# A change to a kernel

A Trainium2 kernel in raw Bass. Each change is traced through the code before it is run; then its result is given, and at the end why.

## The inputs

The reference program's inputs, by name, type and shape:

~~~text
L0_attn_x: float32 [16, 512, 128]
L0_attn_Wq: float32 [128, 128]
L0_attn_Wk: float32 [128, 128]
L0_attn_Wv: float32 [128, 128]
L0_attn_Wproj: float32 [128, 128]
L0_attn_lambda_q1: float32 [4]
L0_attn_lambda_k1: float32 [4]
L0_attn_lambda_q2: float32 [4]
L0_attn_lambda_k2: float32 [4]
L0_ffn_ln1_w: float32 [128]
L0_ffn_ln2_w: float32 [128]
L0_ffn_Wq: float32 [128, 128]
L0_ffn_Wk: float32 [128, 32]
L0_ffn_Wv: float32 [128, 32]
L0_ffn_Wo: float32 [128, 128]
L0_ffn_Wr: float32 [128, 8]
L0_ffn_Wg: float32 [8, 128, 256]
L0_ffn_Wu: float32 [8, 128, 256]
L0_ffn_Wd: float32 [8, 256, 128]
L1_attn_Wq: float32 [8, 128, 128]
L1_attn_bq: float32 [8, 128]
L1_attn_Wk: float32 [8, 128, 128]
L1_attn_bk: float32 [8, 128]
L1_attn_Wv: float32 [8, 128, 128]
L1_attn_bv: float32 [8, 128]
L1_attn_Wo: float32 [8, 128, 128]
L1_attn_bo: float32 [8, 128]
L1_attn_ln1_s: float32 [8, 128]
L1_attn_ln1_b: float32 [8, 128]
L1_attn_W1: float32 [8, 128, 512]
L1_attn_b1: float32 [8, 512]
L1_attn_W2: float32 [8, 512, 128]
L1_attn_b2: float32 [8, 128]
L1_attn_ln2_s: float32 [8, 128]
L1_attn_ln2_b: float32 [8, 128]
L1_ffn_fast_b: float32 [16, 16]
L1_ffn_w_fc: float32 [512, 128]
L1_ffn_w_proj: float32 [128, 512]
L1_ffn_u: float32 [512, 16]
L1_ffn_v: float32 [16, 128]
L1_ffn_gate: float32 []
~~~

## The kernel

This version passes the check below. Parts that the changes do not touch are left out, as marked.

~~~python
from contextlib import ExitStack
import concourse.bass as bass
from concourse import mybir
F32 = mybir.dt.float32
BF16 = mybir.dt.bfloat16
F32R = mybir.dt.float32r
ALU = mybir.AluOpType
ACT = mybir.ActivationFunctionType
AX = mybir.AxisListType
P = 128
SEQ = 512
NT = SEQ // P
# ... lines 13 to 21 left out
E = 8
REGION = 16 * SEQ + SEQ
TILES = 39
# ... lines 25 to 31 stand in the diff
def tile_of(T, b, t):
    return T[:, ds(NT * b + t, 1), :].rearrange("p a d -> p (a d)")
def grouped_attention(nc, C, XT, H, R, NB):
# ... lines 35 to 47 left out
    with ExitStack() as ctx:
        def sb(name, shape, dt=F32):
            return ctx.enter_context(nc.sbuf_tensor("ga_" + name, shape, dt))
        def sem(name):
            own.append(nc.alloc_semaphore(name="ga_" + name))
            return own[-1]
# ... lines 54 to 89 left out
        blank = sb("blank", [P, ROW])
# ... lines 91 to 93 left out
        rows = sb("rows", [P, 2, NT, ROW])
        hT = sb("hT", [P, SEQ])
        logit = sb("logit", [P, NT, E])
        top = sb("top", [P, NT, 8])
        topi = sb("topi", [P, NT, 8], mybir.dt.uint32)
        topf = sb("topf", [P, 2, NT])
        one = sb("one", [P, 2, NT, E])
        sel = sb("sel", [P, NT, E], BF16)
# ... lines 102 to 107 stand in the diff
        plan = flat[:, TILES * E:TILES * E + 2 * TILES].rearrange("p (i k) -> p i k", i=2)
        first_row, steps, tile_no, upto = (
            vecs[:, 0:8], vecs[:, 8:24], vecs[:, 24:24 + TILES], vecs[:, 24 + TILES:88 + TILES])
        xs = R["xs"]
# ... lines 112 to 114 left out
        S = ctx.enter_context(nc.psum_tensor("ga_S", [P, 6, 512], F32))
# ... lines 116 to 162 left out
        y_ready = sem("y_ready")
# ... lines 164 to 169 left out
        row_ready = sem("row_ready")
# ... lines 171 to 174 left out
        sel_ready = sem("sel_ready")
        ranks_filled = sem("ranks_filled")
# ... lines 177 to 183 stand in the diff
        padded = sem("padded")
        def exists(c):
            return 0 <= c < NB
# ... lines 187 to 192 left out
        def pe_program(pe):
# ... lines 194 to 250 left out
            def turn_y(p):
                bank_free()
                pe.wait_ge(y_ready, p + 1)
# ... lines 254 to 265 left out
            def turn_h(r):
                bank_free()
                pe.wait_ge(row_ready, r + 1)
                for t in range(NT):
                    last = pe.transpose(M[:, t * P:(t + 1) * P], rows[:, r % 2, t, 0:P],
# ... lines 271 to 297 left out
            def mask(banks, turned):
                for half in range(2):
                    for i in range(2):
                        r = slice(64 * i, 64 * i + 64)
                        pe.matmul(banks[:, i, :].rearrange("p (a n) -> p a n", a=NT)[
                                      :, :, 64 * half:64 * half + 64],
                                  C["half_masks"][r, turned, half, :],
                                  C["identb"][r, r].unsqueeze(1).to_broadcast([64, NT, 64]),
# ... lines 306 to 433 left out
        def act_program(act):
            def copy_xT(c):
# ... lines 436 to 438 left out
                act.activation(xnT[:, :], M[:, :], ACT.Copy).then_inc(xT_copied, 1)
            def copy_v(c):
# ... lines 441 to 443 left out
                act.activation(V[:, c % BUF, :, :, 0:VD].rearrange("p t h d -> p (t h) d"),
                               M[:, 0:P].rearrange("p (a d) -> p a d", d=VD), ACT.Copy
                               ).then_inc(v_taken, 1)
            def copy_sum(c):
# ... lines 448 to 450 left out
                act.activation(restK[:, :], M[0:KV * HD, :], ACT.Copy).then_inc(sum_copied, 1)
            def copy_max(c):
# ... lines 453 to 457 left out
                act.activation(mT[:, :], Mb[0:48, 0:SEQ], ACT.Copy).then_inc(mT_copied, 1)
            def copy_o(b, g):
# ... lines 460 to 463 left out
                act.activation(oT[:, :], O[:, :], ACT.Copy).then_inc(o_copied, 1)
            def copy_yT(p):
                act.wait_ge(yT_filled, p + 1)
                act.activation(yT[:, :], M[:, :], ACT.Copy).then_inc(yT_copied, 1)
            def squares(p):
                act.wait_ge(clipped, p + 1)
                if p:
                    act.wait_ge(row_ready, p)
                for t in range(NT):
                    last = act.activation(junk[:, t, :], tile_of(H, p, t), ACT.Square,
                                          accum_out=ss[:, t:t + 1])
                last.then_inc(squared, 1)
            def copy_h(r):
# ... lines 477 to 479 left out
                act.activation(hT[:, :], M[:, :], ACT.Copy).then_inc(h_copied, 1)
            def exponentials(n, part):
# ... lines 482 to 488 left out
                if part == 0:
                    act.activation(pt[:, 0:16, :].rearrange("p (a b) q -> p a b q", b=4)[:, :, 0, :],
                                   blocks(0, 0, 4), ACT.Exp, scale=SCALE)
                    last = act.activation(
                        pt[:, 7:19, :].rearrange("p (a b) q -> p a b q", b=3)[:, :, 0, :],
                        blocks(1, 0, 4), ACT.Exp, scale=SCALE)
                elif part == 1:
                    for i, at in ((0, 1), (1, 17)):
                        act.activation(pt[:, at:at + 3, :], blocks(i, 0, 3), ACT.Exp, scale=SCALE)
                    last = act.activation(pt[:, 9:12:2, :], s[:, :, 3 * P:4 * P], ACT.Exp, scale=SCALE)
                else:
                    last = act.activation(
# ... lines 501 to 506 stand in the diff
                p, c, c2, c3, r = b - 1, b + 1, b + 2, b + 3, b - 2
                for s in range(8):
# ... lines 509 to 524 left out
                    if attending:
                        exponentials(n, 1)
                    if s == 0 and exists(c2):
# ... lines 528 to 533 stand in the diff
                        copy_xT(c3)
                    if attending:
# ... lines 536 to 543 stand in the diff
                if c == 1:
                    pool.wait_ge(xn_ready, 1)
                pool.tensor_tensor(rstd[:, 0, :], mv[:, :, 1], C["ln_eps"][:, :], ALU.add)
                pool.drain()
                pool.tensor_tensor(rstd[:, 0, :], rstd[:, 0, :], C["half"][:, 0:NT], ALU.pow)
# ... lines 549 to 555 left out
                pool.tensor_tensor(rstd[:, 1, :], rstd[:, 1, :], C["half"][:, 0:NT], ALU.pow)
# ... lines 557 to 560 left out
            def normalise(c):
                if c:
                    pool.wait_ge(xT_filled, c)
                for t in range(NT):
                    last = pool.tensor_scalar(xn[:, t, :], tile_of(XT, c, t), mv[:, t, 0:1],
                                              rstd[:, 2, t:t + 1], ALU.subtract, ALU.mult)
                last.then_inc(xn_ready, 1)
            def residual(c):
                for t in range(NT):
                    last = pool.tensor_scalar(tile_of(H, c, t), tile_of(XT, c, t), mv[:, t, 0:1],
                                              rstd[:, 0, t:t + 1], ALU.subtract, ALU.mult)
# ... lines 572 to 575 left out
            def third_q(c):
                pool.wait_ge(q_two, c + 1)
                pool.tensor_tensor(partsQ[:, 2, :], rotB[:, :], partsQ[:, 1, :], ALU.subtract
                                   ).then_inc(q_split, 1)
            def third_k(c):
                pool.wait_ge(k_two, c + 1)
                pool.tensor_tensor(partsK[:, 2, :], restK[:, :], partsK[:, 1, :], ALU.subtract
                                   ).then_inc(k_split, 1)
            def clip(p):
                pool.wait_ge(sum_done, p + 1)
                h = H[:, 4 * p:4 * p + 4, :]
                pool.tensor_scalar(h, h, 100.0, -100.0, ALU.min, ALU.max).then_inc(clipped, 1)
            def make_rows(p):
# ... lines 589 to 591 left out
                pool.tensor_tensor(ss[:, :], ss[:, :], C["half"][:, 0:NT], ALU.pow)
                pool.drain()
                if p >= 2:
                    pool.wait_ge(h_turned, p - 1)
                    pool.wait_ge(scattered[p % 2], 16 * 2 * NT * (p // 2))
                pool.tensor_scalar(rows[:, p % 2, :, P], token[:, :], float(SEQ * p), None, ALU.add)
# ... lines 598 to 606 stand in the diff
                    pool.wait_ge(second_rows, 1)
                elif tiles[0] == 0:
# ... lines 609 to 620 stand in the diff
            for b in range(-3, NB + 2):
                p, c2, c3, r = b - 1, b + 2, b + 3, b - 2
                for s in range(8):
# ... lines 624 to 631 left out
                    if s == 5 and 1 <= c3 < NB:
                        residual(c3)
                    if s == 5 and exists(p):
# ... lines 635 to 640 stand in the diff
                pool.wait_ge(scattered[half], 16 * 2 * NT * (NB // 2))
        def dve_program(v):
            def measure(c):
# ... lines 644 to 651 left out
            def centre(c):
# ... lines 653 to 655 left out
                for t in range(NT):
                    last = v.tensor_scalar(xn[:, t, :], tile_of(XT, c, t), mv[:, t, 0:1],
                                           rstd[:, 2, t:t + 1], ALU.subtract, ALU.mult)
# ... lines 659 to 671 left out
            def split_k(c):
# ... lines 673 to 677 left out
                v.tensor_tensor(restK[:, :], restK[:, :], partsK[:, 0, :], ALU.subtract)
                v.drain()
                v.tensor_copy(partsK[:, 1, :], restK[:, :]).then_inc(k_two, 1)
            def split_q(c):
# ... lines 682 to 686 left out
                v.tensor_tensor(rotB[:, :], rotA[:, :], partsQ[:, 0, :], ALU.subtract)
# ... lines 688 to 719 left out
            def combine(b, g):
                v.wait_ge(o_turned, 4 * b + g + 1)
                o = M[:, :].rearrange("p (a d) -> p a d", d=32)
                v.reciprocal(rsum[:, :], o[:, :, VD])
# ... lines 724 to 727 left out
                shares = rsum[:, :].rearrange("p (t c) -> p t c", t=NT).unsqueeze(3)
                last = v.tensor_tensor(lanes, o[:, :, 0:VD].rearrange("p (t c) d -> p t c d", t=NT),
                                       shares.to_broadcast([P, NT, 4, VD]), ALU.mult)
                last.then_inc(o_used, 1)
                if g == 3:
                    v.wait_ge(o_used, 4 * b + 4)
                    v.sem_inc(y_ready, 1)
            def add_out(p):
                v.wait_ge(proj_filled, p + 1)
                v.wait_ge(h_ready, p + 1)
                h = H[:, 4 * p:4 * p + 4, :]
                v.tensor_tensor(h, M[:, :].rearrange("p (t d) -> p t d", t=NT), h, ALU.add
                                ).then_inc(sum_done, 1)
            def choose(r):
# ... lines 742 to 745 left out
                for t in range(NT):
                    v.max(top[:, t, :], logit[:, t, :])
# ... lines 748 to 755 stand in the diff
                v.tensor_tensor(one[:, :, :, :].rearrange("p j t e -> p (j t) e"),
                                C["iota8"][:, :].unsqueeze(1).to_broadcast([P, 2 * NT, E]),
                                topf[:, :, :].rearrange("p j t -> p (j t)").unsqueeze(2
                                ).to_broadcast([P, 2 * NT, E]), ALU.is_equal)
# ... lines 760 to 762 left out
            def place(r):
                v.wait_ge(ranks_filled, r + 1)
                v.tensor_tensor(pos[:, :, :], M[:, 0:NT * E].rearrange("p (t e) -> p t e", t=NT),
                                run[:, :].unsqueeze(1).to_broadcast([P, NT, E]), ALU.add)
# ... lines 767 to 774 left out
                if r >= 2:
                    v.wait_ge(scattered[r % 2], 16 * 2 * NT * (r // 2))
                v.tensor_copy(R["slot"][:, r % 2, :, :], slotf[:, :, :]).then_inc(slots_ready, 1)
            def make_plan():
# ... lines 779 to 782 left out
                v.tensor_copy(R["pads"][:, :], run[:, :]).then_inc(pads_ready, 1)
                v.wait_ge(row_ready, NB)
                v.wait_ge(h_turned, NB - 1)
# ... lines 786 to 791 stand in the diff
                v.drain()
                v.tensor_tensor(over[:, 0:16, :].rearrange("p k e -> p e k"),
                                n.unsqueeze(2).to_broadcast([P, E, 16]),
                                steps.unsqueeze(1).to_broadcast([P, E, 16]), ALU.is_gt)
# ... lines 796 to 798 left out
                v.tensor_tensor(over[:, 0:E, :], tiles.unsqueeze(1).to_broadcast([P, E, E]),
# ... lines 800 to 803 left out
                v.tensor_tensor(over[:, :, :], below.unsqueeze(1).to_broadcast([P, TILES, E]),
                                tile_no.unsqueeze(2).to_broadcast([P, TILES, E]), ALU.is_le)
# ... lines 806 to 808 left out
                v.tensor_tensor(over[:, :, :], over[:, :, :],
                                tiles.unsqueeze(1).to_broadcast([P, TILES, E]), ALU.mult)
# ... lines 811 to 813 left out
                v.tensor_tensor(plan[:, 0, :], tile_no, plan[:, 0, :], ALU.subtract)
# ... lines 815 to 818 left out
                                       in1=plan[:, 0, :], op0=ALU.mult, op1=ALU.add)
                v.drain()
# ... lines 821 to 842 stand in the diff
            v.tensor_scalar(wk[:, :], wk[:, :], lnw[:, 0:1], None, ALU.mult)
            v.tensor_scalar(wv[:, :], wv[:, :], lnw[:, 0:1], None, ALU.mult).then_inc(w_scaled, 1)
# ... lines 845 to 849 left out
            for b in range(-3, NB + 2):
# ... lines 851 to 894 left out
                if b == -2:
                    for m in range(AHEAD - 7):
# ... lines 897 to 903 stand in the diff
                if c >= 2:
                    sp.wait_ge(q_loaded, 32 * (c - 1))
                sp.dma_start(stq[c % 2, :, 0:3, :], partsQ[:, 0:1, :].to_broadcast([P, 3, SEQ])
                             ).then_inc(q_stored, 16)
                sp.dma_start(stq[c % 2, :, 3:5, :], partsQ[:, 1:2, :].to_broadcast([P, 2, SEQ])
# ... lines 909 to 955 left out
            for e in range(2):
                sp.dma_start(kT[64 * e + KR:64 * e + KR + 3, :, :, :].rearrange("p c g n -> p (c g) n"),
                             mT[0:3, :].unsqueeze(1).to_broadcast([3, BUF * KV, SEQ])
                             ).then_inc(ones_loaded, 16)
            sp.wait_ge(zeroed, 1)
            for k in range(SPARE):
                sp.dma_start(rows_of(xs, E * REGION + SEQ * k),
                             blank[:, :].unsqueeze(1).to_broadcast([P, NT, ROW])).then_inc(padded, 16)
# ... lines 964 to 974 left out
            for e in range(E):
                row = sp.value_load(R["pads"][0:1, e:e + 1], min_val=0, max_val=E * REGION)
                sp.dma_start(rows_of(xs, row), blank[:, :].unsqueeze(1).to_broadcast([P, NT, ROW])
# ... lines 978 to 988 left out
def diff_attention(nc, C, XT, NB):
# ... lines 990 to 998 left out
    with ExitStack() as ctx:
        def sb(name, shape, dt=F32):
            return ctx.enter_context(nc.sbuf_tensor("da_" + name, shape, dt))
        def sem(name):
            own.append(nc.alloc_semaphore(name="da_" + name))
            return own[-1]
# ... lines 1005 to 1060 left out
        loaded = [[sem("q_loaded0"), sem("q_loaded1")], [sem("k_loaded0"), sem("k_loaded1")]]
# ... lines 1062 to 1073 left out
        y_ready = sem("y_ready")
# ... lines 1075 to 1079 left out
        def pe_program(pe):
# ... lines 1081 to 1159 left out
            def turn_y(p):
                pe.wait_ge(y_ready, p + 1)
# ... lines 1162 to 1175 left out
            def score_diagonal(n):
                if n % 4 == 0:
                    pe.wait_ge(loaded[Q][n // 4 % 2], 32 * (n // 8 + 1))
                    pe.wait_ge(loaded[K][n // 4 % 2], 32 * (n // 8 + 1))
# ... lines 1180 to 1287 left out
        def act_program(act):
            def copy_xT(c):
# ... lines 1290 to 1292 left out
                act.activation(xnT[:, :], M[:, 0, :], ACT.Copy).then_inc(xT_copied, 1)
# ... lines 1294 to 1298 left out
            def rms(c, x):
# ... lines 1300 to 1305 left out
                act.activation(rs[:, x, :], rs[:, x, :], ACT.Exp, scale=-0.5).then_inc(rs_ready[x], 1)
# ... lines 1307 to 1314 left out
            def copy_yT(p):
                act.wait_ge(yT_filled, p + 1)
                act.activation(yT[:, :], M[:, 1, :], ACT.Copy).then_inc(yT_copied, 1)
# ... lines 1318 to 1331 left out
            act.activation(lam_s[:, 2:4], lam_s[:, 0:2], ACT.Exp).then_inc(lam_exps, 1)
# ... lines 1333 to 1408 left out
        def dve_program(v):
# ... lines 1410 to 1455 left out
            def combine(b, g):
# ... lines 1457 to 1471 left out
                if g == 3:
                    last.then_inc(y_ready, 1)
# ... lines 1474 to 1542 left out
        def sp_program(sp):
# ... lines 1544 to 1546 left out
            def store_q(c):
                if c >= 2:
                    sp.wait_ge(loaded[Q][1], 32 * (c - 1))
# ... lines 1550 to 1555 left out
            def store_k(c):
                if c >= 2:
                    sp.wait_ge(loaded[K][1], 32 * (c - 1))
                sp.wait_ge(one_ready[K], c + 1)
                sp.dma_start(stk[c % 2, :, 0:3, :], parts[:, K, 0:1, :].to_broadcast([P, 3, SEQ])
                             ).then_inc(stored[K], 16)
                sp.wait_ge(two_ready[K], c + 1)
                sp.dma_start(stk[c % 2, :, 3:5, :], parts[:, K, 1:2, :].to_broadcast([P, 2, SEQ])
# ... lines 1564 to 1566 left out
            def load(c, x, dram, T, half):
# ... lines 1568 to 1571 left out
                for e in range(2):
# ... lines 1573 to 1576 left out
                    ).then_inc(loaded[x][half], 16)
# ... lines 1578 to 1582 left out
            for i in range(4):
                sp.dma_start(lam[:, i, :], C["lam_dram"][i].unsqueeze(0).to_broadcast([P, 4])
# ... lines 1585 to 1611 left out
def rows_of(D, row):
    return D[ds(row, SEQ), :].rearrange("(t p) d -> p t d", p=P)
def expert_tiles(nc, C, R, NBLK):
    F = 256
    FC = F // P
    XR = 3
    YR = 3
    own = []
    with ExitStack() as ctx:
        def sb(name, shape, dt=F32):
            return ctx.enter_context(nc.sbuf_tensor("moe_" + name, shape, dt))
        def ps(name, shape, dt=F32):
            return ctx.enter_context(nc.psum_tensor("moe_" + name, shape, dt))
        def sem(name):
            own.append(nc.alloc_semaphore(name="moe_" + name))
            return own[-1]
        w = sb("w", [P, XR, 3, F])
        lnw = sb("lnw", [P, 1])
        x = sb("x", [P, XR, NT, ROW])
        xT = sb("xT", [P, 2, SEQ])
        sg = sb("sg", [P, FC, SEQ])
# ... lines 1633 to 1638 stand in the diff
        D = ps("D", [P, 2, 512])
        M = ps("M", [P, 512])
        w_loaded = [sem("w_loaded%d" % k) for k in range(XR)]
        lnw_loaded = sem("lnw_loaded")
        x_loaded = [sem("x_loaded%d" % k) for k in range(XR)]
# ... lines 1644 to 1649 left out
        y_ready = sem("y_ready")
        dest_ready = sem("dest_ready")
        y_stored = [sem("y_stored%d" % k) for k in range(YR)]
# ... lines 1653 to 1658 left out
        def pe_program(pe):
            def turn(j):
                pe.wait_ge(x_loaded[j % XR], 16 * (j // XR + 1))
                if j:
                    pe.wait_ge(xT_copied, j)
                for t in range(NT):
                    last = pe.transpose(M[:, t * P:(t + 1) * P], x[:, j % XR, t, 0:P], C["ident"][:, :])
                last.then_inc(x_turned, 1)
            def gate_up(j, f):
                if f == 0:
                    pe.wait_ge(xT_copied, j + 1)
                    pe.wait_ge(w_loaded[j % XR], 16 * (j // XR + 1))
                if j:
                    pe.wait_ge(a_ready, FC * (j - 1) + f + 1)
                for k in range(2):
                    last = pe.matmul(GU[:, f, k, :], w[:, j % XR, k, f * P:(f + 1) * P],
                                     xT[:, j % 2, :], start=True, stop=True)
                last.then_inc(gu_filled, 1)
            def down(j):
                pe.wait_ge(a_ready, FC * j + FC)
                if j >= 2:
                    pe.wait_ge(y_ready, j - 1)
                for t in range(NT):
                    for f in range(FC):
                        last = pe.matmul(D[:, j % 2, t * P:(t + 1) * P],
                                         aT[:, j % 2, f, t * P:(t + 1) * P],
                                         w[:, j % XR, 2, f * P:(f + 1) * P],
# ... lines 1686 to 1697 left out
        def act_program(act):
# ... lines 1699 to 1703 left out
            def copy_x(j):
# ... lines 1705 to 1707 left out
                act.activation(xT[:, j % 2, :], M[:, :], ACT.Copy, scale=lnw[:, 0:1]
                               ).then_inc(xT_copied, 1)
            def high_part(k):
# ... lines 1711 to 1713 left out
                act.activation(parts[:, k % 2, 0, :, :], raw[:, k % 2, :, :], ACT.Copy
# ... lines 1715 to 1724 left out
        def dve_program(v):
            def gated(j, f):
                v.wait_ge(silu_ready, FC * j + f + 1)
                if j >= 2:
                    v.wait_ge(down_filled, j - 1)
                v.tensor_tensor(aT[:, j % 2, f, :], GU[:, f, 1, :], sg[:, f, :], ALU.mult
# ... lines 1731 to 1741 stand in the diff
                v.tensor_tensor(parts[:, k % 2, 1, :, :], raw[:, k % 2, :, :],
                                parts[:, k % 2, 0, :, :].bitcast(F32), ALU.subtract
# ... lines 1744 to 1753 left out
        def pool_program(pool):
            for j in range(TILES):
                pool.wait_ge(dest_ready, j + 1)
                pool.wait_ge(y_ready, j + 1)
                for t in range(NT):
                    pool.indirect_dma_start(
                        R["ys"][:, :], bass.IndirectOffsetOnAxis(ap=dest[:, j % YR, t:t + 1], axis=0),
                        y[:, j % YR, t * P:(t + 1) * P], None, bounds_check=2 * NTOK - 1, oob_is_err=False
                        ).then_inc(y_stored[j % YR], 16)
            for k in range(YR):
                pool.wait_ge(y_stored[k], 16 * NT * ((TILES + YR - 1 - k) // YR))
        def sp_program(sp):
            def load_x(j):
                row = sp.value_load(R["plan"][0:1, 0, j:j + 1], min_val=0, max_val=LAST_ROW)
                sp.dma_start(x[:, j % XR, :, :], rows_of(R["xs"], row)).then_inc(x_loaded[j % XR], 16)
            def load_w(j):
                e = sp.value_load(R["plan"][0:1, 1, j:j + 1], min_val=0, max_val=E - 1)
                sp.dma_start(w[:, j % XR, :, :],
                             C["experts_dram"][ds(e, 1), :, :, :].rearrange("a p k f -> p (a k) f")
                             ).then_inc(w_loaded[j % XR], 16)
# ... lines 1774 to 1780 left out
            def store_parts(k):
                sp.wait_ge(low_ready, k + 1)
                sp.dma_start(R["split"][k], parts[:, k % 2, :, :, :].bitcast(F32)).then_inc(parts_stored[k % 2], 16)
            for j in range(XR):
# ... lines 1785 to 1790 left out
            for j in range(TILES):
                if j + XR < TILES:
                    sp.wait_ge(x_turned, j + 1)
                    sp.wait_ge(dest_ready, j + 1)
                    load_x(j + XR)
                    sp.wait_ge(y_ready, j + 1)
                    load_w(j + XR)
# ... lines 1798 to 1811 left out
def collect(nc, C, XT, H, XC, R, NB):
    GR = 4
    own = []
    with ExitStack() as ctx:
        def sb(name, shape, dt=F32):
            return ctx.enter_context(nc.sbuf_tensor("tc_" + name, shape, dt))
        def sem(name):
            own.append(nc.alloc_semaphore(name="tc_" + name))
            return own[-1]
        g = sb("g", [P, GR, 2, NT, P])
        acc = sb("acc", [P, NT, P])
        stats = sb("stats", [P, NT, 6])
        mv = sb("mv", [P, 2, NT, 2])
        rstd = sb("rstd", [P, 2, NT])
        offset = sb("offset", [P, 2, NT])
# ... lines 1827 to 1834 stand in the diff
        xn_ready = sem("xn_ready")
        x_turned = sem("x_turned")
        x_copied = sem("x_copied")
        def pe_program(pe):
            for b in range(NB):
                pe.wait_ge(xn_ready, b + 1)
                if b >= 2:
                    pe.wait_ge(x_copied, b - 1)
                for t in range(NT):
                    last = pe.transpose(M[:, b % 2, t * P:(t + 1) * P], xn[:, b % 2, t, :],
# ... lines 1845 to 1856 stand in the diff
                    act.wait_ge(x_turned, b - 1)
                for t in range(NT):
                    last = act.activation(xn[:, b % 2, t, :], XT[:, NT * b + t, :], ACT.Identity,
                                          bias=offset[:, b % 2, t:t + 1], scale=rstd[:, b % 2, t:t + 1])
                last.then_inc(xn_ready, 1)
# ... lines 1862 to 1882 stand in the diff
                    pool.wait_ge(xn_ready, b - 1)
                pool.tensor_tensor(rstd[:, b % 2, :], mv[:, b % 2, :, 1], C["ln_eps"][:, :], ALU.add)
                pool.drain()
                pool.tensor_tensor(rstd[:, b % 2, :], rstd[:, b % 2, :], C["half"][:, 0:NT], ALU.pow)
                pool.drain()
                pool.tensor_tensor(offset[:, b % 2, :], mv[:, b % 2, :, 0], rstd[:, b % 2, :], ALU.mult)
# ... lines 1889 to 1908 stand in the diff
                v.drain()
                v.tensor_tensor(x, x, acc[:, :, :], ALU.add)
# ... lines 1911 to 1925 left out
        def sp_program(sp):
            for b in range(NB):
                if b >= GR:
                    sp.wait_ge(summed, b - GR + 1)
                for j in range(2):
                    sp.dma_start(g[:, b % GR, j, :, :], rows_of(R["ys"], NTOK * j + SEQ * b)
                                 ).then_inc(loaded[b % GR], 16)
# ... lines 1933 to 1940 left out
def ternary_weights(nc, C, ctx):
    def sb(name, shape):
        return ctx.enter_context(nc.sbuf_tensor("ff_" + name, shape, F32))
# ... lines 1944 to 1948 left out
    return W, C["sems"].enter_context(nc.semaphore("ff_w_loaded"))
def load_ternary_weights(sp, C, W, w_loaded):
# ... lines 1951 to 1955 left out
    sp.dma_start(W["gate"][:, :], C["gate_dram"].to_broadcast([P, 1])).then_inc(w_loaded, 16)
def ternary_stage(nc, C, XT, XC, W, NB):
# ... lines 1958 to 1961 left out
    with ExitStack() as ctx:
        def sb(name, shape, dt=F32):
            return ctx.enter_context(nc.sbuf_tensor("ff_" + name, shape, dt))
        def ps(name, shape, dt=F32):
            return ctx.enter_context(nc.psum_tensor("ff_" + name, shape, dt))
        def sem(name):
            return C["sems"].enter_context(nc.semaphore("ff_" + name))
# ... lines 1969 to 1993 left out
        y_ready = sem("y_ready")
        stored = [sem("stored0"), sem("stored1")]
        def pe_program(pe):
# ... lines 1997 to 2018 left out
            def down(b):
                if b >= 2:
                    pe.wait_ge(y_ready, b - 1)
# ... lines 2022 to 2043 left out
        def act_program(act):
            def copy_xT(c):
# ... lines 2046 to 2048 left out
                act.activation(xT[:, c % 2, :], M[:, :], ACT.Copy).then_inc(xT_copied, 1)
# ... lines 2050 to 2060 left out
        def pool_program(pool):
            def rsqrt_stats(c):
# ... lines 2063 to 2066 left out
                pool.tensor_tensor(rstd[:, c % 2, :], rstd[:, c % 2, :], C["half"][:, 0:NT],
                                   ALU.pow).then_inc(rstd_ready, 1)
# ... lines 2069 to 2079 left out
        def dve_program(v):
# ... lines 2081 to 2102 left out
            def give(b):
# ... lines 2104 to 2106 left out
                v.tensor_tensor(yo[:, b % 2, :, :],
                                Y[:, b % 2, :].rearrange("p (t n) -> p t n", t=NT),
                                XT[:, 4 * b:4 * b + 4, :], ALU.add).then_inc(y_ready, 1)
# ... lines 2110 to 2130 left out
        with nc.Block() as block:
            @block.sync
            def _(sp):
                for b in range(NB):
                    sp.wait_ge(y_ready, b + 1)
# ... lines 2136 to 2145 left out
def linear_blocks(nc, C, R, XC, NBLK, NB):
# ... lines 2147 to 2150 left out
    with ExitStack() as ctx:
        def sb(name, shape, dt=F32):
            return ctx.enter_context(nc.sbuf_tensor("lb_" + name, shape, dt))
        def ps(name, shape, dt=F32):
            return ctx.enter_context(nc.psum_tensor("lb_" + name, shape, dt))
        def sem(name):
            return C["sems"].enter_context(nc.semaphore("lb_" + name))
# ... lines 2158 to 2192 left out
        H = ps("H", [P, 2, 512])
# ... lines 2194 to 2402 left out
        def act_program(act):
            def part(g, old, on):
                if on(1):
# ... lines 2406 to 2414 left out
                    act.activation(rt[:, :], lt[:, :], ACT.Exp, scale=-1.0).then_inc(rt_ready, 1)
# ... lines 2416 to 2462 left out
            def ternary(k):
                if k == 0:
                    act.wait_ge(fv_filled, 1)
                    act.activation(W["fv"][:, :], Q[0:16, 0:P], ACT.Copy).then_inc(fv_copied, 1)
# ... lines 2467 to 2475 left out
        def pool_program(pool):
# ... lines 2477 to 2488 left out
            def low_of_state(i):
                pool.tensor_tensor(part_of_x(i, 1), state(i), part_of_x(i, 0).bitcast(F32),
                                   ALU.subtract).then_inc(xs_ready, 1)
# ... lines 2492 to 2548 left out
        def dve_program(v):
# ... lines 2550 to 2622 left out
            def ternary(k):
                w, ti = W["wfc"][:, :, :], W["tfc"][:, :, :]
                scl, rcp = W["scl"], W["rcp"]
                if k == 0:
# ... lines 2627 to 2635 left out
                    v.reciprocal(rcp[:, :], scl[:, :]).then_inc(w_scales_ready, 1)
                if k == 1:
                    v.tensor_tensor(ti, w, rcp[:, 0:KC].unsqueeze(2).to_broadcast([P, KC, P]),
# ... lines 2639 to 2644 left out
                    v.tensor_scalar(ti, ti, MAGIC, 1.0, ALU.subtract, ALU.min)
                    v.drain()
                if k == 2:
                    v.scalar_tensor_tensor(out=ti, in0=ti, scalar=-1.0, in1=w, op0=ALU.max,
                                           op1=ALU.subtract)
# ... lines 2650 to 2652 left out
                    v.tensor_tensor(w, ti, scl[:, 0:KC].unsqueeze(2).to_broadcast([P, KC, P]),
# ... lines 2654 to 2661 left out
        with nc.Block() as block:
            @block.sync
            def _(sp):
                sp.dma_start(prm[:, 0:BQ1, 0:NBLK], C["prm_dram"]).then_inc(prm_loaded, 16)
                def load(k, used):
                    if used:
                        sp.wait_ge(v_filled, NB * k)
                    sp.dma_start(wqkv[:, :, :, :].bitcast(F32), R["split"][k][:, :, 0:3, :]
# ... lines 2670 to 2675 left out
                    sp.dma_start(w1[:, :, :, :].bitcast(F32), R["split"][k][:, :, 3:7, :]).then_inc(w1_loaded, 16)
# ... lines 2677 to 2688 left out
def layer_stack_kernel(nc, C):
    NB, NBLK = C["x_dram"].shape[0], C["bqkv_dram"].shape[0]
    NTILES = NB * NT
    with ExitStack() as sems, ExitStack() as ctx:
        def sb(name, shape, dt=F32):
            return ctx.enter_context(nc.sbuf_tensor(name, shape, dt))
        C = dict(C, sems=sems)
        XT = sb("XT", [P, NTILES, P])
        ident = sb("ident", [P, P])
        identb = sb("identb", [P, P], BF16)
        half = sb("half", [P, NT])
        rms_eps = sb("rms_eps", [P, 1])
# ... lines 2701 to 2707 stand in the diff
             "ys": nc.dram_tensor("moe_ys", (2 * NTOK, P), F32, kind="Internal").ap(),
             "split": nc.dram_tensor("lb_split", (NBLK, P, 2, 7, P), F32, kind="Internal").ap()}
# ... lines 2710 to 2712 left out
        with ExitStack() as actx:
            half_masks = actx.enter_context(nc.sbuf_tensor("half_masks", [P, 2, 2, P], BF16))
            with nc.sbuf_tensor("masks", [P, 2, 2, P], F32) as masks, nc.Block() as block:
# ... lines 2716 to 2731 left out
            H = actx.enter_context(nc.sbuf_tensor("H", [P, NTILES, P], F32))
            grouped_attention(nc, A, XT, H, R, NB)
            expert_tiles(nc, C, R, NBLK)
            W, ff_loaded = ternary_weights(nc, C, actx)
            C = dict(C, ff_weights=W, ff_loaded=ff_loaded)
            with nc.sbuf_tensor("XC", [P, NB, SEQ], F32) as XC:
                collect(nc, C, XT, H, XC, R, NB)
                linear_blocks(nc, C, R, XC, NBLK, NB)
                ternary_stage(nc, C, XT, XC, W, NB)
def kernel(**inputs):
# ... lines 2742 to 2745 left out
    B, T, D = i["L0_attn_x"].shape
# ... lines 2747 to 2811 left out
    C["out_dram"] = nc.dram_tensor("out_dram", (B, T, D), F32, kind="ExternalOutput").ap()
# ... lines 2813 to 2815 left out
~~~

## The check

Each version is built for the chip and then run in the instruction-level simulator with its race detector on. The run must end, and the outputs must be finite and agree with the reference within bounds. A version can fail by a data race, a semaphore race, a deadlock, NaN or inf, wrong values, a read of memory that it has not written, or a refusal by the build. The simulator fills memory that was never written with NaN and refuses most reads of bytes that still belong to an earlier tile. The race detector takes semaphore waits and drains, with what follows from them, as order. Queue order serves between TensorE's matmuls and transposes, except in the row-tile case below; on another engine it does not order a compute instruction's write after an earlier compute instruction's read, whatever the distance. It also counts as data races, when nothing orders them, two engines on one PSUM bank and 32-partition quadrant, reads included; two matmuls from different row tiles of one tiling mode into one bank and quadrant; and two Pool instructions in which different Q7 cores both read or both write the same 16 partitions, the cores being counted from each operand's start partition. A wait on an engine's compute instruction covers its earlier compute instructions. Most reads of SBUF or PSUM bytes last written under another tensor's name are refused, padding included.

## Change 1, to the kernel above

~~~diff
--- before.py
+++ after.py
@@ -25,7 +25,7 @@
 SPARE = 7
 LAST_ROW = E * REGION + (SPARE - 1) * SEQ
 ROUTE_VECS = 24 + TILES + E * E + 4
-ROW = P + 1
+ROW = P + 2
 NTOK = 16 * SEQ
 def ds(start, size):
     return bass.ds(start, size)
@@ -102,6 +102,10 @@
         run = sb("run", [P, E])
         pos = sb("pos", [P, NT, E])
         slotf = sb("slotf", [P, 2, NT])
+        gap = sb("gap", [P, 2, NT])
+        ratio = sb("ratio", [P, 2, NT])
+        weight = sb("weight", [P, NT])
+        minus_one = sb("minus_one", [P, NT])
         count = sb("count", [P, 3, E])
         flat = xn[:, :, :].rearrange("p t d -> p (t d)")
         over = flat[:, 0:TILES * E].rearrange("p (k e) -> p k e", e=E)
@@ -177,7 +181,9 @@
         ranks_taken = sem("ranks_taken")
         slots_ready = sem("slots_ready")
         scattered = [sem("scattered0"), sem("scattered1")]
-        gap_exp = sem("gap_exp")
+        gap_ready = sem("gap_ready")
+        ratio_ready = sem("ratio_ready")
+        weighted = sem("weighted")
         pads_ready = sem("pads_ready")
         second_rows = sem("second_rows")
         plan_ready = sem("plan_ready")
@@ -501,6 +507,11 @@
                         pt[:, 2:20, :].rearrange("p (i a) q -> p i (a q)", i=2)[:, :, 3 * P:5 * P],
                         s[:, :, 0:2 * P], ACT.Exp, scale=SCALE)
                 last.then_inc(probs, 1)
+            def ratios(r):
+                act.wait_ge(gap_ready, r + 1)
+                if r >= 2:
+                    act.wait_ge(scattered[r % 2], 16 * 2 * NT * (r // 2))
+                act.activation(ratio[:, r % 2, :], gap[:, r % 2, :], ACT.Exp).then_inc(ratio_ready, 1)
             act.preload_act_table_set("natural_log_exp_and_others")
             act.wait_ge(zeroed, 1)
             for b in range(-3, NB + 2):
@@ -528,6 +539,8 @@
                         copy_sum(c2)
                     if s == 2 and exists(c2):
                         copy_v(c2)
+                    if s == 2 and exists(r):
+                        ratios(r)
                     if s == 3 and exists(p):
                         copy_yT(p)
                     if s == 5 and exists(c3):
@@ -536,8 +549,6 @@
                         exponentials(n, 2)
                     if s == 6 and exists(p):
                         squares(p)
-            act.wait_ge(slots_ready, NB)
-            act.activation(R["share"][:, 0, :], R["share"][:, 0, :], ACT.Exp).then_inc(gap_exp, 1)
         def pool_program(pool):
             def scales(c):
                 pool.wait_ge(stats_ready, c + 1)
@@ -598,9 +609,17 @@
                 pool.tensor_tensor(rows[:, p % 2, :, 0:P], H[:, 4 * p:4 * p + 4, :],
                                    ss[:, :].unsqueeze(2).to_broadcast([P, NT, P]), ALU.mult
                                    ).then_inc(row_ready, 1)
+            def weigh_rows(r):
+                pool.wait_ge(ratio_ready, r + 1)
+                pool.tensor_scalar(weight[:, :], ratio[:, r % 2, :], 1.0, None, ALU.add)
+                pool.drain()
+                pool.wait_ge(row_ready, r + 1)
+                pool.tensor_tensor(rows[:, r % 2, :, P + 1], weight[:, :], minus_one[:, :], ALU.pow
+                                   ).then_inc(weighted, 1)
             def scatter(r, j, tiles):
                 done = 16 * 2 * NT * (r // 2)
-                pool.wait_ge(row_ready, r + 1)
+                if j == 0:
+                    pool.wait_ge(weighted, r + 1)
                 if j == 0:
                     pool.wait_ge(slots_ready, r + 1)
                 elif r == NB - 1:
@@ -609,12 +628,15 @@
                     pool.wait_ge(scattered[r % 2], done + 16 * NT)
                     pool.tensor_scalar(rows[:, r % 2, :, P], rows[:, r % 2, :, P],
                                        float(NTOK), None, ALU.add)
+                    pool.tensor_tensor(rows[:, r % 2, :, P + 1], rows[:, r % 2, :, P + 1],
+                                       ratio[:, r % 2, :], ALU.mult)
                     pool.drain()
                 for t in tiles:
                     pool.indirect_dma_start(
                         xs[:, :], bass.IndirectOffsetOnAxis(ap=R["slot"][:, r % 2, j, t:t + 1], axis=0),
                         rows[:, (r + j) % 2 if r == NB - 1 else r % 2, t, :], None
                         ).then_inc(scattered[r % 2], 16)
+            pool.memset(minus_one[:, :], -1.0)
             scales(0)
             residual(0)
             scales(1)
@@ -635,6 +657,8 @@
                         clip(p)
                     if s == (5 if p == NB - 1 else 6) and exists(p):
                         make_rows(p)
+                    if s == 4 and exists(r):
+                        weigh_rows(r)
                     if s >= 4 and exists(r):
                         scatter(r, s // 6, ((0, 1), (2, 3))[s % 2])
             for half in range(2):
@@ -748,8 +772,10 @@
                 v.drain()
                 for t in range(NT):
                     v.max_index(topi[:, t, :], top[:, t, :], logit[:, t, :])
-                v.tensor_tensor(R["share"][:, 0, NT * r:NT * r + NT], top[:, :, 1], top[:, :, 0],
-                                ALU.subtract)
+                if r >= 2:
+                    v.wait_ge(ratio_ready, r - 1)
+                v.tensor_tensor(gap[:, r % 2, :], top[:, :, 1], top[:, :, 0], ALU.subtract
+                                ).then_inc(gap_ready, 1)
                 v.drain()
                 v.tensor_copy(topf[:, :, :].rearrange("p j t -> p t j"), topi[:, :, 0:2])
                 v.drain()
@@ -786,6 +812,9 @@
                 v.wait_ge(scattered[1 - last], 16 * 2 * NT * (NB // 2))
                 v.tensor_scalar(rows[:, 1 - last, :, P], rows[:, last, :, P], float(NTOK), None, ALU.add)
                 v.tensor_copy(rows[:, 1 - last, :, 0:P], rows[:, last, :, 0:P])
+                v.wait_ge(weighted, NB)
+                v.tensor_tensor(rows[:, 1 - last, :, P + 1], rows[:, last, :, P + 1], ratio[:, last, :],
+                                ALU.mult)
                 v.drain()
                 v.sem_inc(second_rows, 1)
                 v.tensor_tensor(n, run[:, :], first_row, ALU.subtract)
@@ -821,22 +850,14 @@
                 v.tensor_scalar(plan[:, 1, :], plan[:, 1, :], float(E - 1), None, ALU.min)
                 v.drain()
                 v.tensor_copy(R["plan"][:, :, :], plan[:, :, :]).then_inc(plan_ready, 1)
-            def make_shares():
-                e, w = R["share"][:, 0, :], R["share"][:, 1, :]
-                v.wait_ge(gap_exp, 1)
-                v.tensor_scalar(w, e, 1.0, None, ALU.add)
-                v.drain()
-                v.reciprocal(w, w)
-                v.drain()
-                v.tensor_tensor(e, e, w, ALU.mult)
-                v.drain()
             measure(0)
             v.memset(mT[0:3, :], 1.0).then_inc(ones_made, 1)
             v.memset(V[:, :, :, :, :], 0.0)
             v.memset(bm[:, :, :], BIG)
             v.drain()
             v.memset(blank[:, 0:P], 0.0)
-            v.memset(blank[:, P:ROW], 2.0 * NTOK)
+            v.memset(blank[:, P:P + 1], 2.0 * NTOK)
+            v.memset(blank[:, P + 1:ROW], 0.0)
             v.memset(V[:, :, :, :, VD:VD + 1], 1.0).then_inc(zeroed, 1)
             v.wait_ge(lead_loaded, 16 * 4)
             v.tensor_scalar(wq[:, :, :], wq[:, :, :], lnw[:, 0:1], None, ALU.mult)
@@ -897,7 +918,6 @@
                         for part in range(3):
                             take_max(m, part)
             make_plan()
-            make_shares()
         def sp_program(sp):
             def store_q(c):
                 sp.wait_ge(q_split, c + 1)
@@ -1633,6 +1653,7 @@
         aT = sb("aT", [P, 2, FC, SEQ])
         y = sb("y", [P, YR, SEQ])
         dest = sb("dest", [P, YR, NT], mybir.dt.uint32)
+        weight = sb("weight", [P, YR, NT])
         raw = sb("raw", [P, 2, 7, P])
         parts = sb("parts", [P, 2, 2, 7, P], F32R)
         GU = ps("GU", [P, FC, 2, 512])
@@ -1731,11 +1752,16 @@
                                 ).then_inc(a_ready, 1)
             def take(j):
                 v.wait_ge(down_filled, j + 1)
-                v.tensor_copy(y[:, j % YR, :], D[:, j % 2, :]).then_inc(y_ready, 1)
+                v.wait_ge(dest_ready, j + 1)
+                v.tensor_tensor(y[:, j % YR, :].rearrange("p (t d) -> p t d", t=NT),
+                                D[:, j % 2, :].rearrange("p (t d) -> p t d", t=NT),
+                                weight[:, j % YR, :].unsqueeze(2).to_broadcast([P, NT, P]), ALU.mult
+                                ).then_inc(y_ready, 1)
             def address(j):
                 v.wait_ge(x_loaded[j % XR], 16 * (j // XR + 1))
                 if j >= YR:
                     v.wait_ge(y_stored[j % YR], 16 * NT * (j // YR))
+                v.tensor_copy(weight[:, j % YR, :], x[:, j % XR, :, P + 1])
                 v.tensor_copy(dest[:, j % YR, :], x[:, j % XR, :, P]).then_inc(dest_ready, 1)
             def low_part(k):
                 v.wait_ge(high_ready, k + 1)
@@ -1827,8 +1853,7 @@
         xn = sb("xn", [P, 2, NT, P])
         M = ctx.enter_context(nc.psum_tensor("tc_M", [P, 2, 512], F32))
         loaded = [sem("loaded%d" % k) for k in range(GR)]
-        first_scaled = sem("first_scaled")
-        second_scaled = sem("second_scaled")
+        choices_added = sem("choices_added")
         summed = sem("summed")
         stats_ready = sem("stats_ready")
         rstd_ready = sem("rstd_ready")
@@ -1845,12 +1870,6 @@
                                         C["ident"][:, :])
                 last.then_inc(x_turned, 1)
         def act_program(act):
-            def scale_second(b):
-                act.wait_ge(loaded[b % GR], 32 * (b // GR + 1))
-                for t in range(NT):
-                    last = act.activation(g[:, b % GR, 1, t, :], g[:, b % GR, 1, t, :], ACT.Copy,
-                                          scale=R["share"][:, 0, NT * b + t:NT * b + t + 1])
-                last.then_inc(second_scaled, 1)
             def normalise(b):
                 act.wait_ge(rstd_ready, b + 1)
                 if b >= 2:
@@ -1862,21 +1881,16 @@
             def copy_x(b):
                 act.wait_ge(x_turned, b + 1)
                 act.activation(XC[:, b, :], M[:, b % 2, :], ACT.Copy).then_inc(x_copied, 1)
-            scale_second(0)
-            scale_second(1)
             for b in range(NB):
-                if b + 2 < NB:
-                    scale_second(b + 2)
                 if b:
                     copy_x(b - 1)
                 normalise(b)
             copy_x(NB - 1)
         def pool_program(pool):
-            def scale_first(b):
+            def add_choices(b):
                 pool.wait_ge(loaded[b % GR], 32 * (b // GR + 1))
-                pool.tensor_tensor(g[:, b % GR, 0, :, :], g[:, b % GR, 0, :, :],
-                                   R["share"][:, 1, NT * b:NT * b + NT].unsqueeze(2
-                                   ).to_broadcast([P, NT, P]), ALU.mult).then_inc(first_scaled, 1)
+                pool.tensor_tensor(g[:, b % GR, 0, :, :], g[:, b % GR, 0, :, :], g[:, b % GR, 1, :, :],
+                                   ALU.add).then_inc(choices_added, 1)
             def scales(b):
                 pool.wait_ge(stats_ready, b + 1)
                 if b >= 2:
@@ -1889,20 +1903,17 @@
                 pool.drain()
                 pool.tensor_scalar(offset[:, b % 2, :], offset[:, b % 2, :], -1.0, None, ALU.mult
                                    ).then_inc(rstd_ready, 1)
-            scale_first(0)
-            scale_first(1)
+            add_choices(0)
+            add_choices(1)
             for b in range(NB):
                 if b + 2 < NB:
-                    scale_first(b + 2)
+                    add_choices(b + 2)
                 scales(b)
         def dve_program(v):
             def add_experts(b):
                 x = XT[:, NT * b:NT * b + NT, :]
-                v.wait_ge(first_scaled, b + 1)
-                v.tensor_tensor(acc[:, :, :], g[:, b % GR, 0, :, :], H[:, NT * b:NT * b + NT, :], ALU.add)
-                v.drain()
-                v.wait_ge(second_scaled, b + 1)
-                v.tensor_tensor(acc[:, :, :], acc[:, :, :], g[:, b % GR, 1, :, :], ALU.add
+                v.wait_ge(choices_added, b + 1)
+                v.tensor_tensor(acc[:, :, :], g[:, b % GR, 0, :, :], H[:, NT * b:NT * b + NT, :], ALU.add
                                 ).then_inc(summed, 1)
                 v.drain()
                 v.tensor_scalar(acc[:, :, :], acc[:, :, :], 100.0, -100.0, ALU.min, ALU.max)
@@ -2701,7 +2712,6 @@
         ln_eps = sb("ln_eps", [P, NT])
         iota8 = sb("iota8", [P, 8])
         R = {"slot": sb("slot", [P, 2, 2, NT], mybir.dt.uint32),
-             "share": sb("share", [P, 2, NTILES]),
              "plan": sb("plan", [P, 2, TILES], mybir.dt.int32),
              "pads": sb("pads", [P, E], mybir.dt.int32),
              "xs": nc.dram_tensor("moe_xs", (E * REGION + SPARE * SEQ, ROW), F32, kind="Internal").ap(),
~~~

### Trace

**Step 1. Hunks in order.**
- `ROW = P + 2` widens `rows`, `blank`, `moe_x` and DRAM `moe_xs` by one column.
- New SBUF: `gap`, `ratio` [P,2,4], `weight`, `minus_one` [P,4].
- Semaphores: `gap_exp` out; `gap_ready`, `ratio_ready`, `weighted` in.
- ACT: `ratios(r)` at s == 2; the tail Exp on `share` goes.
- Pool: `weigh_rows`, another wait in `scatter`, a multiply for j == 1, a memset of `minus_one`, a call at s == 4.
- DVE: `choose` writes `gap`; `make_plan` fills column P + 1; `make_shares` goes; `blank` gets a third memset.
- `expert_tiles`: `weight` [P,3,4], written in `address`, used in `take`.
- `collect`: `scale_first` and `scale_second` become `add_choices` on Pool; DVE loses one add.
- `R["share"]` goes.

**Step 2. ROW.** Is column P + 1 written before every read? `blank` gets `[:, 0:P]`, `[:, P:P + 1]` and `[:, P + 1:ROW]`, all ahead of the V memset that increments `zeroed`, and SP waits for `zeroed`. A wait on an engine's compute instruction covers its earlier compute instructions, so `blank` is whole. In `rows` the column comes from `weigh_rows`, and `scatter` with j == 0 waits `weighted, r + 1`. The transposes in `turn_h` and `turn` take only `0:P`. Growth is about 132 bytes per partition in attention, while dropping `share` frees 2·NTILES·4 (512 at NB = 16). Space is no matter.

**Step 3. `gap`.** DVE writes `gap[:, r % 2, :]` after `top` and a drain. For r = 2 it first waits `ratio_ready >= 1`, meaning `ratios(0)` has read that slot; for r = 15, `>= 14`, meaning `ratios(13)`. ACT waits `gap_ready, r + 1`. Both directions are ordered by semaphores.

**Step 4. `ratio`.** Readers of slot r % 2 are `weigh_rows(r)`, the multiply in `scatter(r, 1, (0,1))`, and `make_plan` for the last r. `ratios(2)` waits `scattered[0] >= 128`, all eight scatters of r = 0. The last four are issued after the multiply and its drain, so the overwrite is ordered. Could increments from r = 2 meet that wait? Those scatters need `weighted >= 3`, which needs `ratios(2)` itself, so no. `make_plan` reads slot `last`, after which no `ratios` follows.

**Step 5. `weigh_rows`.** `weight` has a single slot. `weigh_rows(0)` writes it, drains, and reads it in the pow. `weigh_rows(1)` overwrites it one b later; queue order does not cover a write after a read here. Between them `scatter(0, 1, (0,1))` runs at s == 6 with `pool.drain()`, which orders them; r = 14 before r = 15 takes the same branch, since only r == NB - 1 goes elsewhere. `minus_one` is memset on Pool ahead of `scales(0)`, which drains. Operands are SBUF fp32, and pow with a tensor exponent is the form already used with `half`. The base is at least 1, so no NaN arises. All operands start at partition 0, so each Q7 core stays on its own partitions.

**Step 6. Column P + 1 of `rows`.** `weigh_rows(r)` overwrites what the scatters of r - 2 read; it follows `make_rows(r)`, which waited `scattered[p % 2]` for them. The in-place multiply for j == 1 follows `wait_ge(scattered[r % 2], done + 16 * NT)`. Only the four j == 0 scatters can have raised it that far, and they began after `weighted`, so both the earlier write and the DMA reads are covered. The two column updates are disjoint, and the drain precedes the next DMAs.

**Step 7. Last block.** NB even, last = 1. DVE has waited `scattered[0]` in full, then `weighted, NB`, then writes `rows[:, 0, :, P + 1]` from `rows[:, 1]` times `ratio[:, 1]`, drains, and increments `second_rows`. Does the wait close a cycle? `weighted` NB needs `ratio_ready` NB, then `gap_ready` NB, from a `choose` issued before `make_plan`. Pool reaches `second_rows` only after `weigh_rows(15)` and the j == 0 scatters. Visibility of `ratio` on DVE follows through `weighted`. No cycle.

**Step 8. `ratios` at s == 2.** Could ACT stop there while DVE needs a later ACT step to reach `choose(r)`? In the printed part of ACT's step, `copy_h` does not appear after `exponentials(n, 1)`, so its call is earlier in some step's body; its s, and DVE's place for `choose`, are left out. Pool at s == 4 already waited `slots_ready, r + 1`, and its s == 5 `clip` leads on to later work, so `choose` belongs early in the step. Nothing printed shows a cycle, but this is not closed fully.

**Step 9. `expert_tiles`.** `take(j)` now waits `dest_ready, j + 1`, raised by DVE itself in `address(j)`. If `take(j)` came first in the loop, DVE would hang at j = 0. The loop is left out, yet `take` overwrites `y[:, j % YR]` with no `y_stored` wait of its own; among printed lines only the wait inside `address(j)` protects it, so `address(j)` must precede. `weight[:, j % YR]`: `address(3)` waits `y_stored[0] >= 64`, whose DMAs waited `y_ready` from `take(0)`; overwrite ordered. The copy precedes the one carrying `dest_ready`, so `load_x(j + XR)` waits for both reads of `x`. The multiply has one PSUM input and one SBUF broadcast, which the Trainium skill's PSUM page permits on VectorE (at most one tensor from PSUM).

**Step 10. `collect`.** `add_choices(b)` waits `32 * (b // GR + 1)`, both loads. DVE waits `choices_added`, adds g0 to H and raises `summed`; SP's reload at b + 4 follows, and the Pool read of g1 is covered through the chain. Trip b = 2: Pool needs load 4, SP needs `summed >= 1`, DVE needs `choices_added >= 1`, given before the loop. Trip b = 13 needs load 15, hence `summed >= 12`, hence `choices_added >= 12`, already issued at trip 9. The removed ACT block waited only on `loaded`, for which Pool now waits. `acc` keeps its drain before the clip.

**Step 11. Values.** Formerly e = exp(top1 - top0), w = 1/(1 + e), result g0·w + g1·e·w. Now the first scatter carries (1 + e)^-1 and the second that times e; experts multiply before storing. Same sum. Pad rows carry weight 0 and destination 2·NTOK, beyond the bound.

**Step 12. Forecast.** No fault is found. The riskiest new access is the overwrite of `ratio` two blocks later, closed by `act.wait_ge(scattered[r % 2], 16 * 2 * NT * (r // 2))`. The residue is a deadlock from the unseen place of `choose` against `ratios` at s == 2. The forecast is a pass.

Verdict before the run: it passes the check (chance of passing: 84 in 100).

### Result

The version passed the check.

## Why change 1 passed

A near version failed with a data race:

~~~text
RaceCondition: Single-core race (core 0)
READ(moe_weight) without proper synchronization with prior op WRITE(moe_weight) which is DVE instruction #1912, but this READ is only synchronized with DVE instructions through #1911.
Prior Instruction I-25670 : DVE TensorCopy wait:S[moe_x_loaded0]>=16 out=[dt.float32@moe_weight_set:[[12, 128], [1, 4]]] in=[dt.float32@moe_x_set+129:[[1560, 128], [130, 4]]] 
Current Instruction I-25680 : DVE TensorTensor wait:S[moe_down_filled]>=1 out=[dt.float32@moe_y_set:[[1536, 128], [1, 512]]] in=[dt.float32@moe_D_set:[[1024, 128], [1, 512]], dt.float32@moe_weight_set:[[12, 128], [1, 4], [0, 128]]] op=AluOpType.mult  update:S[moe_y_ready]++1
~~~

From that version to this one:

~~~diff
--- before.py
+++ after.py
@@ -1753,4 +1753,5 @@
             def take(j):
                 v.wait_ge(down_filled, j + 1)
+                v.wait_ge(dest_ready, j + 1)
                 v.tensor_tensor(y[:, j % YR, :].rearrange("p (t d) -> p t d", t=NT),
                                 D[:, j % 2, :].rearrange("p (t d) -> p t d", t=NT),
~~~

The easiest place to break is `weight` in `expert_tiles`. DVE itself writes it in `address(j)` and reads it in `take(j)`, and that the read is issued after the write is not taken as proof that the write has completed.

In the near version `take` waited only for `down_filled`, which says the matmuls are done and nothing about the copy into `weight`. The message names the pair: I-25670, the TensorCopy from `moe_x_set+129` (129 is column `P + 1`) into `moe_weight`, and I-25680, the TensorTensor that multiplies D by it. The read was synchronized only through #1911, while the write is #1912.

The one added line, `v.wait_ge(dest_ready, j + 1)`, closes this. `dest_ready` rises on the copy into `dest`, issued right after the copy into `weight`, and a wait on an engine's compute instruction covers its earlier compute instructions. That rule is in the check's text. The VectorE skill page likewise says that its drain does not make a same-engine read after a write safe, though in its measurements one intervening DVE op removed the staleness. Here the `dest` copy intervenes, so the near version's effect on a chip is open (not run).

The later overwrite in `address(j + YR)` waits for `y_stored`, whose DMAs follow `y_ready` from `take(j)`.

The trace in hindsight. The forecast was right. Step 9 came nearest: it found the new wait and "The copy precedes the one carrying `dest_ready`", but used these for the reads of `x` and for a possible hang. It never says that without the wait the read of `weight` would race with DVE's own write. Step 12 ranked `ratio` as riskiest instead.

Step 8 rested on the unseen place of `choose`, and step 9 inferred the unseen order of `address(j)` and `take(j)`. The passing run settles both doubts for the simulator: no deadlock arises. Step 7's `last = 1` also stands on a left-out line.

To carry over. When a change gives a VectorE instruction a new operand that VectorE wrote earlier, look for a wait or drain that covers that write; a wait on the other operand's producer, here the matmuls, need not cover it.
